# A change to a kernel

A Trainium2 kernel in Tile for eight cores. Each change is traced through the code before it is run; then its result is given, and at the end why.

## The inputs

From the reference program:

~~~python
kernel_name = 'mk_recurrent_d1_jaxref_r4_187eda'
~~~

The reference program's inputs, by name, type and shape, before any split over the cores:

~~~text
L0_attn_x: bfloat16 [2, 2048, 512]
L0_attn_norm_w: bfloat16 [512]
L0_attn_norm_b: bfloat16 [512]
L0_attn_x_proj_w: bfloat16 [256, 512]
L0_attn_dt_proj_w: bfloat16 [512, 128]
L0_attn_dt_proj_b: bfloat16 [512]
L0_attn_A_log: bfloat16 [512, 64]
L0_attn_D_param: bfloat16 [512]
L0_attn_out_proj_w: bfloat16 [512, 512]
L0_ffn_wa: bfloat16 [512, 16]
L0_ffn_rg: bfloat16 [16, 512, 256]
L0_ffn_rgb: bfloat16 [16, 256]
L0_ffn_rw1: bfloat16 [16, 512, 256]
L0_ffn_rb1: bfloat16 [16, 256]
L0_ffn_rw2: bfloat16 [16, 256, 512]
L0_ffn_rb2: bfloat16 [16, 512]
L0_ffn_sg: bfloat16 [2, 512, 256]
L0_ffn_sgb: bfloat16 [2, 256]
L0_ffn_sw1: bfloat16 [2, 512, 256]
L0_ffn_sb1: bfloat16 [2, 256]
L0_ffn_sw2: bfloat16 [2, 256, 512]
L0_ffn_sb2: bfloat16 [2, 512]
~~~

## The kernel

This version passes the check below.

~~~python
import itertools
from concourse import mybir
import concourse.bass as bass
from concourse.masks import make_identity
from concourse.kernels.custom_comms.mesh import tile_mesh_allgather_device, tile_mesh_alltoall_device
F32 = mybir.dt.float32
BF = mybir.dt.bfloat16
AF = mybir.ActivationFunctionType
ALU = mybir.AluOpType
RG = [list(range(8))]
EPS = 1e-5
NT = 16
NR = 4
ND = 5
E_R, E_S = 16, 2
def input_shard_spec():
    own = ("core_b", "hbm")
    return {
        "L0_attn_dt_proj_w": (own, None),
        "L0_attn_dt_proj_b": (own,),
        "L0_attn_A_log": (own, None),
    }
def kernel(tc, ins, outs):
    nc = tc.nc
    V, A, G, T, S = nc.vector, nc.scalar, nc.gpsimd, nc.tensor, nc.sync
    out = outs[0]
    g = {k[3:]: v[tuple(slice(None) for _ in v.shape)] for k, v in ins.items()}
    x = g["attn_x"]
    xf = x.flatten_outer_dims()
    pid = nc.partition_id()
    qoff = (pid % 4) * 128
    brow = (pid // 4) * 2048
    with tc.sbuf_pool(name="const", bufs=1) as cp, \
         tc.sbuf_pool(name="work", bufs=2) as wp, \
         tc.tile_pool(name="dram", bufs=1, space=bass.MemoryType.DRAM) as dp, \
         tc.psum_pool(name="psA", bufs=3) as psA, \
         tc.psum_pool(name="psV", bufs=3) as psV, \
         tc.psum_pool(name="psM", bufs=2) as psM:
        def mtile(shape, dtype=F32):
            return psM.tile(shape, dtype, tag="m", name="m")
        xin = {}
        def front_load(i0, n):
            W = n * 128
            xt = wp.tile([128, 2, 512], BF, name="xt")
            xo = wp.tile([128, 2, 128], BF, name="xo")
            rows = xf[bass.ds(brow + i0 * 128, W), :]
            rowso = xf[bass.ds(brow + i0 * 128, W), bass.ds(qoff, 128)]
            for o in range(2):
                S.dma_start(out=xt[64 * o:64 * o + 64, 0:n, :],
                            in_=rows.rearrange("(n t o) d -> o t n d", t=64, o=2)[o])
            for o in range(2):
                S.dma_start(out=xo[64 * o:64 * o + 64, 0:n, :],
                            in_=rowso.rearrange("(n t o) d -> o t n d", t=64, o=2)[o])
            return xt, xo
        xpw = wp.tile([128, 2, 512], BF, name="xpw", tag="big", bufs=1)
        S.dma_start(out=xpw[:], in_=g["attn_x_proj_w"].rearrange("(a p) d -> p a d", p=128))
        xin[0] = front_load(0, 2)
        A.preload_act_table_set("natural_log_exp_and_others")
        ident = cp.tile([128, 128], BF, name="ident")
        make_identity(nc, ident[:])
        ones = cp.tile([1, 128], BF, name="ones")
        V.memset(ones[:], 1.0)
        al = wp.tile([128, 64], BF, name="al", bufs=1)
        for s_ in range(4):
            S.dma_start(out=al[32 * s_:32 * s_ + 32, :], in_=g["attn_A_log"].rearrange("(h s c) n -> s h c n", h=2, s=4)[s_])
        ae = wp.tile([128, 64], BF, name="ae", bufs=1)
        A.activation(ae[:], al[:], AF.Exp)
        hm = wp.tile([128, 2, 2], F32, name="hm", bufs=1)
        for gh in range(2):
            V.tensor_reduce(hm[:, gh, :], ident[:].rearrange("p (G g h c) -> p g h G c", G=2, g=2, h=2)[:, gh], axis=mybir.AxisListType.XY, op=ALU.add)
        Ast = cp.tile([128, 2, 128], BF, name="Ast")
        for gh in range(2):
            for h in range(2):
                V.tensor_scalar(Ast[:, gh, 64 * h:64 * h + 64], ae[:], hm[:, gh, h:h + 1], -1.0, op0=ALU.mult, op1=ALU.mult)
        selq = cp.tile([64, 2, 128], BF, name="selq")
        G.memset(selq[:], 0.0)
        for h in range(2):
            V.tensor_copy(selq[:, h, h:h + 127:2], ident[0:64, 0:64])
        onec = cp.tile([64, 1], BF, name="onec")
        V.memset(onec[:], 1.0)
        nw = cp.tile([128, 4], BF, name="nw")
        nb = cp.tile([128, 4], BF, name="nb")
        dpar = cp.tile([128, 4], BF, name="dpar")
        for t_, k_ in ((nw, "attn_norm_w"), (nb, "attn_norm_b"), (dpar, "attn_D_param")):
            S.dma_start(out=t_[:], in_=g[k_].rearrange("(k p) -> p k", p=128))
        nwf = cp.tile([128, 4], F32, name="nwf")
        V.tensor_copy(nwf[:], nw[:])
        dparf = cp.tile([128, 4], F32, name="dparf")
        V.tensor_copy(dparf[:], dpar[:])
        wown = cp.tile([128, 128], BF, name="wown")
        bown = cp.tile([128, 128], BF, name="bown")
        wob = wp.tile([128, 2, 128], BF, name="wob", bufs=1)
        dtb = cp.tile([1, 128], BF, name="dtb")
        S.dma_start(out=wob[:, 0, :], in_=g["attn_norm_w"][bass.ds(qoff, 128)].partition_broadcast(128))
        S.dma_start(out=wob[:, 1, :], in_=g["attn_norm_b"][bass.ds(qoff, 128)].partition_broadcast(128))
        def perm(t2):
            return t2.rearrange("p (h s c) -> p s h c", h=2, s=4)
        for t_, k_ in ((wown, 0), (bown, 1)):
            V.tensor_copy(t_[:].rearrange("p (s h c) -> p s h c", s=4, h=2), perm(wob[:, k_, :]))
        S.dma_start(out=dtb[:], in_=g["attn_dt_proj_b"].unsqueeze(0))
        wdr = cp.tile([128, 4, 128], BF, name="wdr")
        wB = cp.tile([128, 4, 64], BF, name="wB")
        wCd = cp.tile([128, 4, 2, 64], BF, name="wCd")
        wBd = cp.tile([128, 4, 2, 64], BF, name="wBd")
        wraw = wp.tile([128, 4, 256], BF, name="wraw", tag="xsT", bufs=1)
        for k in range(4):
            ps = mtile([128, 256], BF)
            for a_ in range(2):
                T.transpose(ps[:, a_ * 128:(a_ + 1) * 128], xpw[:, a_, k * 128:(k + 1) * 128], ident[:])
            V.tensor_copy(wraw[:, k, :], ps[:])
            V.tensor_scalar(wdr[:, k, :], wraw[:, k, 0:128], nwf[:, k:k + 1], None, op0=ALU.mult)
            V.tensor_scalar(wB[:, k, :], wraw[:, k, 128:192], nwf[:, k:k + 1], None, op0=ALU.mult)
            for h in range(2):
                V.tensor_copy(wBd[:, k, h, :], wB[:, k, :])
                V.tensor_scalar(wCd[:, k, h, :], wraw[:, k, 192:256], nwf[:, k:k + 1], None, op0=ALU.mult)
        psb = mtile([128, 512])
        for k in range(4):
            T.matmul(psb[:, 0:1], wraw[:, k, 0:128], nb[:, k:k + 1], start=(k == 0), stop=(k == 3))
        bdr = cp.tile([128, 1], F32, name="bdr")
        V.tensor_copy(bdr[:], psb[:, 0:1])
        bBn = cp.tile([128, 1], F32, name="bBn")
        bCn = cp.tile([128, 1], F32, name="bCn")
        bBbc = cp.tile([1, 64], BF, name="bBbc")
        for j, (dst, lo) in enumerate(((bBn, 128), (bCn, 192))):
            psb = mtile([128, 512])
            for h in range(2):
                for k in range(4):
                    T.matmul(psb[64 * h:64 * h + 64, 0:1], wraw[:, k, lo:lo + 64], nb[:, k:k + 1], start=(k == 0), stop=(k == 3))
            V.tensor_copy(dst[:], psb[:, 0:1])
        psb = mtile([128, 512])
        for k in range(4):
            T.matmul(psb[0:1, 0:64], nb[:, k:k + 1], wraw[:, k, 128:192], start=(k == 0), stop=(k == 3))
        V.tensor_copy(bBbc[:], psb[0:1, 0:64])
        dtw = wp.tile([128, 128], BF, name="dtw", bufs=1)
        S.dma_start(out=dtw[:], in_=g["attn_dt_proj_w"])
        dtwT = cp.tile([128, 128], BF, name="dtwT")
        ps = mtile([128, 128], BF)
        T.transpose(ps[:], dtw[:], ident[:])
        V.tensor_copy(dtwT[:].rearrange("p (s h c) -> p s h c", s=4, h=2), perm(ps[:]))
        dtbp = cp.tile([1, 128], BF, name="dtbp")
        V.tensor_copy(dtbp[:].rearrange("p (s h c) -> p s h c", s=4, h=2), perm(dtb[:]))
        bdD = [dp.tile([2, 64 * 4160], BF, name=f"bdD{i}") for i in range(ND)]
        XD = [dp.tile([2, 8, 17408], BF, name=f"XD{i}") for i in range(ND)]
        bcD = [dp.tile([128, 64], BF, name=f"bcD{i}") for i in range(8)]
        zt = wp.tile([128, 512], BF, name="zt", bufs=1)
        G.memset(zt[:], 0.0)
        def zero_fill(i):
            for e in range(2):
                S.dma_start(out=XD[i][e, :, 0:16384].rearrange("g (p f) -> p g f", p=32),
                            in_=zt[0:32].unsqueeze(1).to_broadcast([32, 8, 512]))
            for h in range(2):
                S.dma_start(out=bdD[i][h, 0:64 * 4096].rearrange("(p a f) -> p a f", p=64, a=8),
                            in_=zt[0:64].unsqueeze(1).to_broadcast([64, 8, 512]))
        NB = 8
        Cw = [[cp.tile([128, 64, 32], BF, name=f"Cw{i}_{o}") for o in range(2)] for i in range(1)]
        B2s = cp.tile([128, NB, 128], BF, name="B2s")
        for i in range(1):
            for o in range(2):
                G.memset(Cw[i][o][:], 0.0)
        G.memset(B2s[:], 0.0)
        Hb = [cp.tile([128, 2 + 4096], BF, name=f"H{i}") for i in range(2)]
        p1 = cp.tile([128, 4096], BF, name="p1")
        for i in range(2):
            G.memset(Hb[i][:, 0:2], 0.0)
        carry0 = cp.tile([128, 2, 16], BF, name="carry0")
        V.memset(carry0[:], 0.0)
        def rstd(var, n, both, nm):
            v1 = wp.tile([128, n], F32, name=nm + "v1")
            V.tensor_scalar(v1[:], var, EPS, None, op0=ALU.add)
            if both:
                rv = wp.tile([128, n], F32, name=nm + "rv")
                V.reciprocal(rv[:], v1[:])
                V.tensor_tensor(rv[:], rv[:], var, op=ALU.mult)
                V.scalar_tensor_tensor(v1[:], rv[:], EPS, v1[:], op0=ALU.add, op1=ALU.mult)
            ln = wp.tile([128, n], F32, name=nm + "ln")
            A.activation(ln[:], v1[:], AF.Ln)
            r = wp.tile([128, n], F32, name=nm + "r")
            A.activation(r[:], ln[:], AF.Exp, scale=-0.5)
            return r
        fr = {}
        def front(i0, n):
            xt, xo = xin.pop(i0) if i0 in xin else front_load(i0, n)
            W = n * 128
            st = wp.tile([128, 4, 6], F32, name="st")
            mv = wp.tile([128, 4, 2], F32, name="mv")
            for j in range(n):
                V.bn_stats(st[:, j, :], xt[:, j, :])
                V.bn_aggr(mv[:, j, :], st[:, j, :])
            yield
            r = rstd(mv[:, 0:n, 1], n, True, "f")
            yield
            xs = xt
            xso = wp.tile([128, 2, 128], BF, name="xso")
            for j in range(n):
                V.tensor_scalar(xs[:, j, :], xt[:, j, :], mv[:, j, 0:1], r[:, j:j + 1], op0=ALU.subtract, op1=ALU.mult)
                V.tensor_scalar(xso[:, j, :].rearrange("p (s h c) -> p s h c", s=4, h=2), perm(xo[:, j, :]), mv[:, j, 0:1], r[:, j:j + 1], op0=ALU.subtract, op1=ALU.mult)
                yield
            G.tensor_tensor(xso[:, 0:n, :], xso[:, 0:n, :], wown[:].unsqueeze(1).to_broadcast([128, n, 128]), op=ALU.mult)
            G.tensor_tensor(xso[:, 0:n, :], xso[:, 0:n, :], bown[:].unsqueeze(1).to_broadcast([128, n, 128]), op=ALU.add)
            xsT = wp.tile([128, 4, 256], BF, name="xsT", bufs=1)
            ps = mtile([128, 4, 256], BF)
            for j in range(n):
                for k in range(4):
                    T.transpose(ps[:, k, j * 128:(j + 1) * 128], xs[:, j, k * 128:(k + 1) * 128], ident[:])
            A.activation(xsT[:, :, 0:W], ps[:, :, 0:W], AF.Copy)
            if i0 >= 2 and i0 + n < NT:
                xin[i0 + n] = front_load(i0 + n, 2)
            yield
            ps = mtile([128, 2, 256])
            Bn = wp.tile([128, 2, 64], BF, name="Bn", bufs=3)
            drT = wp.tile([128, 256], BF, name="drT", bufs=1)
            xf1 = xsT[:].rearrange("p k (n o t) -> p k n o t", n=2, o=2)[:, :, 0:n, 0, :]
            for k in range(4):
                T.matmul(ps[:, 0, 0:W], wdr[:, k, :], xsT[:, k, 0:W], start=(k == 0), stop=(k == 3))
            for k in range(4):
                T.matmul(ps[:, 1, 0:W // 2].rearrange("p (n t) -> p n t", n=n), wBd[:, k, :, :].rearrange("p h n -> p (h n)"), xf1[:, k], start=(k == 0), stop=(k == 3))
            A.activation(drT[:, 0:W], ps[:, 0, 0:W], AF.Identity, bias=bdr[:, 0:1])
            A.activation(Bn[:, 0:n, :], ps[:, 1, 0:W // 2].rearrange("p (n t) -> p n t", n=n), AF.Identity, bias=bBn[:, 0:1])
            yield
            ps = mtile([128, 256])
            for k in range(4):
                T.matmul(ps[:, 0:W], wCd[:, k, :, :].rearrange("p h n -> p (h n)"), xsT[:, k, 0:W], start=(k == 0), stop=(k == 3))
            Cn = wp.tile([128, 256], BF, name="Cn", bufs=3)
            A.activation(Cn[:, 0:W], ps[:, 0:W], AF.Identity, bias=bCn[:, 0:1])
            yield
            psq = mtile([128, 2, 64])
            for j in range(n):
                for k in range(4):
                    for h in range(2):
                        T.matmul(psq[64 * h:64 * h + 64, j, :], xsT[:, k, j * 128 + 64:j * 128 + 128], wB[:, k, :], start=(k == 0), stop=False)
                for h in range(2):
                    T.matmul(psq[64 * h:64 * h + 64, j, :], ones[:, 0:64], bBbc[:], start=False, stop=True)
            b0 = i0 % NB
            for h in range(2):
                A.activation(B2s[64 * h:64 * h + 64, b0:b0 + n, 64 * h:64 * h + 64], psq[64 * h:64 * h + 64, 0:n, :], AF.Copy)
            yield
            bcp = wp.tile([64, 2, 64], BF, name="bcp", bufs=1)
            V.tensor_tensor(bcp[:, 0:n, :], Bn[0:64, 0:n, :], Cn[0:64, 0:W].rearrange("p (n o t) -> p n o t", n=n, o=2)[:, :, 0, :], op=ALU.mult)
            psn = mtile([64, 2])
            for j in range(n):
                T.matmul(psn[:, j:j + 1], bcp[:, j, :], onec[:], start=True, stop=True)
            qs = wp.tile([64, 2], F32, name="qs", bufs=4)
            A.activation(qs[:, 0:n], psn[:, 0:n], AF.Copy)
            yield
            psz = mtile([128, 2, 128])
            for j in range(n):
                T.matmul(psz[:, j, :], drT[:, j * 128:(j + 1) * 128], dtwT[:], start=True, stop=False)
                T.matmul(psz[:, j, :], ones[:], dtbp[:], start=False, stop=True)
            rz = wp.tile([128, 2, 128], F32, name="rz", bufs=1)
            A.activation(rz[:, 0:n, :], psz[:, 0:n, :], AF.Relu)
            nz = wp.tile([128, 2, 128], F32, name="nz", bufs=1)
            A.activation(nz[:, 0:n, :], psz[:, 0:n, :], AF.Abs)
            yield
            A.activation(nz[:, 0:n, :], nz[:, 0:n, :], AF.Exp, scale=-1.0)
            A.activation(nz[:, 0:n, :], nz[:, 0:n, :], AF.Ln, bias=1.0)
            yield
            dt = wp.tile([128, 2, 128], BF, name="dt", bufs=1)
            V.tensor_tensor(dt[:, 0:n, :], rz[:, 0:n, :], nz[:, 0:n, :], op=ALU.add)
            dtx = wp.tile([128, 2, 128], BF, name="dtx", bufs=4)
            V.tensor_tensor(dtx[:, 0:n, :], dt[:, 0:n, :], xso[:, 0:n, :], op=ALU.mult)
            yield
            ps = mtile([128, 2, 192], BF)
            for j in range(n):
                T.transpose(ps[:, j, 0:128], dt[:, j, :], ident[:])
                T.transpose(ps[:, j, 128:192], dtx[0:64, j, :], ident[0:64, 0:64])
            dtD = wp.tile([128, 2, 192], BF, name="dtD")
            A.activation(dtD[:, 0:n, :], ps[:, 0:n, :], AF.Copy)
            for j in range(n):
                i = i0 + j
                S.dma_start(out=bcD[i % 8][:], in_=dtD[:, j, 128:192])
                S.dma_start(out=XD[i % ND][:].rearrange("e g (c w) -> (g c) e w", c=16)[:, :, 0:64],
                            in_=dtD[:, j, 0:128].rearrange("p (e t) -> p e t", e=2))
                for h in range(2):
                    S.dma_start(out=bdD[i % ND][h].rearrange("(t w) -> t w", t=64)[:, 0:64].rearrange("t (s c) -> t s c", s=4),
                                in_=dtx[64:128, j, :].rearrange("p (s h c) -> p h s c", s=4, h=2)[:, h])
                fr[i] = (qs, Bn, Cn, j, B2s[:, b0 + j, :], dtx)
            yield
        ysb_t = {}
        bd_t = {}
        hst = {}
        def fl(t4):
            return t4[:].rearrange("p G c t -> p (G c) t")
        def mine(k):
            return fr[k // 2], 16 * (k % 2)
        def load(i):
            X = wp.tile([128, 2, 1024], BF, name="X", bufs=2)
            for e in range(2):
                S.dma_start(out=X[:, e, :], in_=XD[i % ND][e, :, 0:16384].rearrange("g (c f) -> g c f", c=16))
            bd = wp.tile([128, 64, 64], BF, name="bd", bufs=2)
            for h in range(2):
                S.dma_start(out=bd[64 * h:64 * h + 64].rearrange("p t c -> p (t c)"), in_=bdD[i % ND][h, 0:64 * 4096].rearrange("(p f) -> p f", p=64))
            bd_t[i] = bd, X
        def pre_u1(k):
            i, gh = k // 2, k % 2
            bc = wp.tile([128, 2, 16, 64], BF, name="bc")
            src = bcD[i % 8][:].rearrange("(G r) t -> G r t", G=2)
            for h in range(2):
                r0 = 32 * gh + 16 * h
                S.dma_start(out=bc[64 * h:64 * h + 64].rearrange("p G c t -> p G (c t)"),
                            in_=src[:, r0:r0 + 16, :].rearrange("G r t -> G (r t)").partition_broadcast(64))
            hst.setdefault(k, {})["bc"] = bc
        def do_u1(k):
            qs, Bn, Cn, j, B2, dtx = fr[k // 2]
            bc = hst[k].pop("bc")
            u1 = wp.tile([128, 2, 16, 64], BF, name="u1", bufs=2)
            (V if k < 2 else G).tensor_tensor(fl(u1), fl(bc), Bn[:, j, :].unsqueeze(1).to_broadcast([128, 32, 64]), op=ALU.mult)
            hst.setdefault(k, {})["u1"] = u1
        def expo(k, e, jb):
            i, gh = k // 2, k % 2
            if jb == 0:
                hst.setdefault(k, {})[e] = wp.tile([128, 2, 16, 64], BF, name=f"E{e}", bufs=(1, 1, 2)[e])
            Eo = hst[k][e]
            X = bd_t[i][1]
            xs_ = ((0,), (1,), (0, 1))[e]
            pa = [psA.tile([128, 512], F32, name="pa") for _ in range(2)]
            for n_, o in enumerate(xs_):
                for Gi in range(2):
                    r0 = 64 * Gi
                    T.matmul(pa[Gi][:], Ast[r0:r0 + 64, gh, :], X[r0:r0 + 64, o, jb * 512:(jb + 1) * 512],
                             start=(n_ == 0), stop=(n_ == len(xs_) - 1))
            for Gi in range(2):
                A.activation(Eo[:, Gi, jb * 8:jb * 8 + 8, :].rearrange("p c t -> p (c t)"), pa[Gi][:], AF.Exp)
        def mcorr(k):
            d = hst[k]
            m = wp.tile([128, 2, 16, 64], BF, name="mm", bufs=1)
            V.tensor_tensor(fl(m), fl(d[1]), fl(d["u1"]), op=ALU.mult)
            corr = wp.tile([128, 2, 16], BF, name="corr")
            if k >= 2:
                o0 = 1 + (k % 2) * 2048
                d["cin"] = Hb[(k // 2 - 1) % 2][:, o0:o0 + 2048].rearrange("p (G c t) -> p G c t", G=2, c=16)[:, :, :, 63]
            else:
                d["cin"] = carry0[:]
            V.tensor_tensor(corr[:], d[2][:, :, :, 0], d["cin"], op=ALU.mult)
            V.memset(d[2][:, :, :, 0], 0.0)
            d["m"], d["corr"] = m, corr
        def pvm(k, b8):
            d = hst[k]
            i, gh = k // 2, k % 2
            Gi, jb = b8 // 2, b8 % 2
            js = slice(jb * 8, jb * 8 + 8)
            cb = Gi * 32 + gh * 16 + jb * 8
            pv = psV.tile([128, 8, 64], F32, name="pv")
            T.matmul(pv[:], fr[i][4], bd_t[i][0][:, :, cb:cb + 8].rearrange("p t c -> p c t"), start=True, stop=False)
            T.matmul(pv[:].rearrange("p c t -> p (c t)"), ident[:], d["m"][:, Gi, js, :].rearrange("p c t -> p (c t)"), start=False, stop=False)
            T.matmul(pv[:, :, 0], ident[:], d["corr"][:, Gi, js], start=False, stop=True)
            d["pv", b8] = pv
        def scan(k, b8):
            d = hst[k]
            Gi, jb = b8 // 2, b8 % 2
            o0 = 1 + (k % 2) * 2048 + b8 * 512
            V.tensor_tensor_scan(Hb[k // 2 % 2][:, o0:o0 + 512],
                                 d[2][:, Gi, jb * 8:jb * 8 + 8, :].rearrange("p c t -> p (c t)"),
                                 d.pop(("pv", b8))[:].rearrange("p c t -> p (c t)"), initial=0.0, op0=ALU.mult, op1=ALU.add)
        def p1f(k):
            d = hst[k]
            H = Hb[k // 2 % 2]
            o0 = (k % 2) * 2048
            pk = p1[:, o0:o0 + 2048]
            V.tensor_tensor(pk, d[0][:].rearrange("p G c t -> p (G c t)"), H[:, o0:o0 + 2048], op=ALU.mult)
            V.tensor_tensor(pk.rearrange("p (G c t) -> p G c t", G=2, c=16)[:, :, :, 0], d[0][:, :, :, 0], d["cin"], op=ALU.mult)
            hst.pop(k)
        def ccopy(i):
            qs, Bn, Cn, j, B2, dtx = fr[i]
            for o in range(2):
                for h in range(2):
                    dst = Cw[0][o][64 * h:64 * h + 64].rearrange("p (a t) m -> p a (t m)", a=4)[:, :, h:h + 15 * 34 + 1:34]
                    A.activation(dst, Cn[64 * h:64 * h + 64, j * 128 + 64 * o:j * 128 + 64 * o + 64].rearrange("p (a b) -> p a b", a=4), AF.Copy)
        def contract(i):
            qs, Bn, Cn, j, B2, dtx = fr[i]
            rd = i // 4
            if i % 4 == 0:
                ysb_t[rd] = wp.tile([128, 8, 64], BF, name="ysb", bufs=3)
            Sq = wp.tile([64, 2, 128], BF, name="Sq")
            V.tensor_scalar(Sq[:], selq[:], qs[:, j:j + 1], None, op0=ALU.mult)
            py = mtile([128, 2, 64])
            def at(base, t):
                return base.rearrange("p (gh G c t) -> p G gh c t", gh=2, G=2, c=16)[:, :, :, :, t]
            for o, src in ((1, Hb[i % 2][:, 1:4097]), (0, p1[:])):
                if o == 0:
                    for h in range(2):
                        T.matmul(py[:, 0, :], Sq[:, h, :], dtx[0:64, j, :].rearrange("p (s h c) -> p h s c", s=4, h=2)[:, h],
                                 start=(h == 0), stop=False, skip_group_check=True)
                for b in range(16):
                    for a in range(4):
                        t = a * 16 + b
                        T.matmul(py[32 * a:32 * a + 32, o, :], Cw[0][o][:, t, :], at(src, t),
                                 start=(b == 0 and o == 1), stop=(b == 15), skip_group_check=True)
            A.activation(ysb_t[rd][:, 2 * (i % 4):2 * (i % 4) + 2, :], py[:], AF.Copy)
            if i + 1 < NT:
                ccopy(i + 1)
        LAST = 2 * NT - 1
        def cycle(k):
            if k + 2 <= LAST:
                pre_u1(k + 2)
            scan(k, 0)
            fs()
            if k < LAST:
                expo(k + 1, 2, 0)
            pvm(k, 3)
            scan(k, 1)
            bs()
            if k < LAST:
                expo(k + 1, 2, 1)
            if k > 0 and k % 2 == 0:
                contract(k // 2 - 1)
            scan(k, 2)
            fs()
            expo(k, 0, 0)
            if k + 2 <= LAST:
                do_u1(k + 2)
            if k < LAST:
                mcorr(k + 1)
            bs()
            expo(k, 0, 1)
            if k % 2 and (k + 3) // 2 < NT:
                load((k + 3) // 2)
            scan(k, 3)
            fs()
            if k + 2 <= LAST:
                expo(k + 2, 1, 0)
            if k < LAST:
                pvm(k + 1, 0)
            bs()
            if k < LAST:
                pvm(k + 1, 1)
            if k + 2 <= LAST:
                expo(k + 2, 1, 1)
            p1f(k)
            fs()
            if k < LAST:
                pvm(k + 1, 2)
            bs()
        xown = cp.tile([128, 4, 512], BF, name="xown")
        xn1 = cp.tile([128, 4, 512], BF, name="xn1")
        xn1T = cp.tile([128, 4, 512], BF, name="xn1T")
        gt = cp.tile([128, 4, 512], BF, name="gt")
        def ffn():
            for rd in range(NR):
                for bb in range(2):
                    S.dma_start(out=xown[64 * bb:64 * bb + 64, rd, :],
                                in_=xf[bass.DynSlice(bb * 2048 + rd * 512 + (pid // 2) * 128 + pid % 2, 64, 2), :])
            st = wp.tile([128, 4, 6], F32, name="st")
            mv = wp.tile([128, 4, 2], F32, name="mv")
            for j in range(4):
                V.bn_stats(st[:, j, :], xown[:, j, :])
                V.bn_aggr(mv[:, j, :], st[:, j, :])
            r = rstd(mv[:, :, 1], 4, False, "o")
            for j in range(4):
                V.tensor_scalar(xn1[:, j, :], xown[:, j, :], mv[:, j, 0:1], r[:, j:j + 1], op0=ALU.subtract, op1=ALU.mult)
                ps = mtile([128, 4, 128], BF)
                for k in range(4):
                    T.transpose(ps[:, k, :], xn1[:, j, k * 128:(k + 1) * 128], ident[:])
                A.activation(xn1T[:, :, j * 128:(j + 1) * 128], ps[:], AF.Copy)
                yield
            wa = wp.tile([128, 4, 16], BF, name="wa", bufs=1)
            S.dma_start(out=wa[:], in_=g["ffn_wa"].rearrange("(k p) e -> p k e", p=128))
            psl = mtile([128, 4, 16])
            for j in range(4):
                for k in range(4):
                    T.matmul(psl[:, j, :], xn1T[:, k, j * 128:(j + 1) * 128], wa[:, k, :], start=(k == 0), stop=(k == 3))
            aff = wp.tile([128, 4, 16], F32, name="aff", bufs=1)
            A.activation(aff[:], psl[:], AF.Exp, scale=-1.0)
            V.tensor_scalar(aff[:], aff[:], 1.0, None, op0=ALU.add)
            V.reciprocal(aff[:], aff[:])
            yield
            comb = wp.tile([128, 4, 18], BF, name="comb", bufs=1)
            V.memset(comb[:], 1.0)
            oh = wp.tile([128, 2, 4, 16], BF, name="oh", bufs=1)
            ohs = wp.tile([128, 4, 16], BF, name="ohs", bufs=1)
            for j in range(4):
                m8 = wp.tile([128, 8], F32, name="m8")
                V.max(m8[:], aff[:, j, :])
                ssum = wp.tile([128, 1], F32, name="ssum")
                V.tensor_tensor(ssum[:], m8[:, 0:1], m8[:, 1:2], op=ALU.add)
                V.reciprocal(ssum[:], ssum[:])
                V.tensor_scalar(c12[:, j, :], m8[:, 0:2], ssum[:, 0:1], None, op0=ALU.mult)
                i8 = wp.tile([128, 8], mybir.dt.uint32, name="i8")
                V.max_index(i8[:], m8[:], aff[:, j, :])
                i8f = wp.tile([128, 2], F32, name="i8f")
                V.tensor_copy(i8f[:], i8[:, 0:2])
                for o in range(2):
                    V.tensor_scalar(oh[:, o, j, :], iot[:], i8f[:, o:o + 1], None, op0=ALU.is_equal)
                V.tensor_scalar(comb[:, j, 0:16], oh[:, 0, j, :], c12[:, j, 0:1], None, op0=ALU.mult)
                V.scalar_tensor_tensor(comb[:, j, 0:16], oh[:, 1, j, :], c12[:, j, 1:2], comb[:, j, 0:16], op0=ALU.mult, op1=ALU.add)
                if j % 2:
                    yield
            V.tensor_tensor(ohs[:], oh[:, 0], oh[:, 1], op=ALU.add)
            psp = mtile([128, 5, 16])
            for j in range(4):
                for jj in range(j + 1):
                    T.matmul(psp[:, j, :], (tri if jj == j else ones128)[:], ohs[:, jj, :], start=(jj == 0), stop=(jj == j))
            for jj in range(4):
                T.matmul(psp[:, 4, :], ones128[:], ohs[:, jj, :], start=(jj == 0), stop=(jj == 3))
            base = wp.tile([128, 5, 16], F32, name="base", bufs=1)
            V.tensor_copy(base[:], psp[:])
            V.tensor_tensor(base[:, 0:4, :], base[:, 0:4, :], iot512[:].unsqueeze(1).to_broadcast([128, 4, 16]), op=ALU.add)
            yield
            dstf = wp.tile([128, 2, 4], F32, name="dstf", bufs=1)
            for o in range(2):
                sel = wp.tile([128, 4, 16], F32, name="sel")
                V.tensor_tensor(sel[:], oh[:, o], base[:, 0:4, :], op=ALU.mult)
                V.tensor_reduce(dstf[:, o, :], sel[:], axis=mybir.AxisListType.X, op=ALU.add)
            V.tensor_copy(dsti[:], dstf[:])
            cntf = wp.tile([128, 1], F32, name="cntf", bufs=1)
            V.tensor_reduce(cntf[:], base[:, 4, :], axis=mybir.AxisListType.X, op=ALU.max)
            V.tensor_copy(cnti[:], cntf[:])
            for j in range(4):
                yield
                scatter(j)
            yield
            ps = mtile([18, 512], BF)
            for j in range(4):
                T.transpose(ps[:, j * 128:(j + 1) * 128], comb[:, j, :], ident[:])
            A.activation(combT[:], ps[:], AF.Copy)
            yield
            gbr = wp.tile([36, 128], BF, name="gbr", bufs=1)
            b1r = wp.tile([36, 128], BF, name="b1r", bufs=1)
            for t_, dst, rn, sn in ((gbr, gbt, "ffn_rgb", "ffn_sgb"), (b1r, b1t, "ffn_rb1", "ffn_sb1")):
                S.dma_start(out=t_[0:32, :], in_=g[rn].rearrange("e (a f) -> (e a) f", a=2))
                S.dma_start(out=t_[32:36, :], in_=g[sn].rearrange("e (a f) -> (e a) f", a=2))
                ps = mtile([128, 36], BF)
                T.transpose(ps[:], t_[:], ident[0:36, 0:36])
                A.activation(dst[:].rearrange("p e a -> p (e a)"), ps[:], AF.Copy)
            S.dma_start(out=b2[0:16, :], in_=g["ffn_rb2"])
            S.dma_start(out=b2[16:18, :], in_=g["ffn_sb2"])
            yield
        CAP = 512
        def scatter(j):
            for o in range(2):
                G.indirect_dma_start(out=Xd[:, :], out_offset=bass.IndirectOffsetOnAxis(ap=dsti[:, o, j:j + 1], axis=0),
                                     in_=xn1[:, j, :], in_offset=None)
        def zero_rows(lo, n, ees=(0, 4, 8, 12)):
            for ee in ees:
                S.dma_start(out=Xd[ee * CAP:(ee + 4) * CAP, :].rearrange("(e r) d -> r e d", e=4)[lo:lo + n],
                            in_=zt[:].unsqueeze(1).to_broadcast([128, 4, 512]))
        Xd = dp.tile([16 * CAP, 512], BF, name="Xd")
        Od = dp.tile([16 * CAP, 512], BF, name="Od")
        iot = cp.tile([128, 16], F32, name="iot")
        G.iota(iot[:], pattern=[[1, 16]], base=0, channel_multiplier=0, allow_small_or_imprecise_dtypes=True)
        iot512 = cp.tile([128, 16], F32, name="iot512")
        G.iota(iot512[:], pattern=[[CAP, 16]], base=0, channel_multiplier=0, allow_small_or_imprecise_dtypes=True)
        ones128 = cp.tile([128, 128], BF, name="ones128")
        V.memset(ones128[:], 1.0)
        tri = cp.tile([128, 128], BF, name="tri")
        G.affine_select(out=tri[:], in_=ones128[:], pattern=[[1, 128]], compare_op=ALU.is_gt, fill=0.0, base=0, channel_multiplier=-1)
        c12 = cp.tile([128, 4, 2], F32, name="c12")
        dsti = cp.tile([128, 2, 4], mybir.dt.uint32, name="dsti")
        cnti = cp.tile([128, 1], mybir.dt.uint32, name="cnti")
        combT = cp.tile([18, 512], BF, name="combT")
        gbt = cp.tile([128, 18, 2], F32, name="gbt")
        b1t = cp.tile([128, 18, 2], F32, name="b1t")
        b2 = cp.tile([18, 512], BF, name="b2")
        acc = cp.tile([128, 4, 512], F32, name="acc")
        def wload(e):
            rg, r1, ee = (g["ffn_rg"], g["ffn_rw1"], e) if e < 16 else (g["ffn_sg"], g["ffn_sw1"], e - 16)
            wg = wp.tile([128, 4, 256], BF, name="wg")
            w1 = wp.tile([128, 4, 256], BF, name="w1")
            S.dma_start(out=wg[:], in_=rg[ee].rearrange("(k p) f -> p k f", p=128))
            S.dma_start(out=w1[:], in_=r1[ee].rearrange("(k p) f -> p k f", p=128))
            return wg, w1
        def w2load(e):
            r2, ee = (g["ffn_rw2"], e) if e < 16 else (g["ffn_sw2"], e - 16)
            w2 = wp.tile([128, 2, 512], BF, name="w2", bufs=3)
            S.dma_start(out=w2[:], in_=r2[ee].rearrange("(a p) d -> p a d", p=128))
            return w2
        def xload(e, ch):
            xe = wp.tile([128, 512], BF, name="xe")
            S.dma_start(out=xe[:], in_=Xd[e * CAP + ch * 128:e * CAP + ch * 128 + 128, :])
            return xe
        def pre_routed(e, ws, xe, gp, hp):
            xeT = wp.tile([128, 4, 128], BF, name="xeT")
            ps = mtile([128, 4, 128], BF)
            for k in range(4):
                T.transpose(ps[:, k, :], xe[:, k * 128:(k + 1) * 128], ident[:])
            A.activation(xeT[:], ps[:], AF.Copy)
            yield
            pg = mtile([128, 4, 128])
            for w in range(2):
                for a in range(2):
                    for k in range(4):
                        T.matmul(pg[:, 2 * w + a, :], ws[w][:, k, a * 128:(a + 1) * 128], xeT[:, k, :], start=(k == 0), stop=(k == 3))
            for w, b_, d_ in ((0, gbt, gp), (1, b1t, hp)):
                for a in range(2):
                    A.activation(d_[:, a, :], pg[:, 2 * w + a, :], AF.Identity, bias=b_[:, e, a:a + 1])
            yield
        def pre_shared(e, ws, gp, hp):
            for w_, b_, d_ in ((ws[0], gbt, gp), (ws[1], b1t, hp)):
                for a in range(2):
                    pg = mtile([128, 512])
                    for k in range(4):
                        T.matmul(pg[:], w_[:, k, a * 128:(a + 1) * 128], xn1T[:, k, :], start=(k == 0), stop=(k == 3))
                    A.activation(d_[:, a, :], pg[:], AF.Identity, bias=b_[:, e, a:a + 1])
                    yield
        def out_routed(e, ch, y, w2):
            po = mtile([128, 512])
            for a in range(2):
                T.matmul(po[:], y[:, a, :], w2[:, a, :], start=(a == 0), stop=(a == 1))
            ob = wp.tile([128, 512], BF, name="ob")
            A.activation(ob[:], po[:], AF.Copy)
            S.dma_start(out=Od[e * CAP + ch * 128:e * CAP + ch * 128 + 128, :], in_=ob[:])
            yield
        def moe():
            ws = wload(16)
            for ph in range(2):
                es = [16, 17, 0, 1, 2, 3] if ph == 0 else list(range(4, 16))
                yh = wp.tile([128, 2, 3072], BF, name="yh", tag="big", bufs=1)
                view = {}
                off = 0
                for e in es:
                    n = 1024 if e >= 16 else 256
                    view[e] = [yh[:, q, off:off + n].rearrange("p (a t) -> p a t", a=2) for q in range(2)]
                    off += n
                xe = xload(es[0], 0) if es[0] < 16 else None
                for n_, e in enumerate(es):
                    nxt = es[n_ + 1] if n_ + 1 < len(es) else (4 if ph == 0 else None)
                    wn = wload(nxt) if nxt is not None else None
                    xn = xload(nxt, 0) if nxt is not None and nxt < 16 and n_ + 1 < len(es) else None
                    if e >= 16:
                        yield from pre_shared(e, ws, *view[e])
                    else:
                        yield from pre_routed(e, ws, xe, *view[e])
                    ws, xe = wn, xn
                A.activation(yh[:, 0, :], yh[:, 0, :], AF.Gelu)
                if ph == 1:
                    overflow()
                A.preload_act_table_set("natural_log_exp_and_others")
                w2n = w2load(es[0])
                w2s = []
                for n_, e in enumerate(es):
                    gp, hp = view[e]
                    V.tensor_tensor(gp, gp, hp, op=ALU.mult)
                    if n_ == 0:
                        yield
                        yield
                    w2, w2n = w2n, (w2load(es[n_ + 1]) if n_ + 1 < len(es) else None)
                    if e >= 16:
                        w2s.append(w2)
                        if e == 17:
                            yield
                            for j in range(4):
                                for hf in range(2):
                                    cs = slice(hf * 256, hf * 256 + 256)
                                    ts = slice(j * 128, j * 128 + 128)
                                    po = mtile([128, 256])
                                    T.matmul(po[:], ident[:], xn1[:, j, cs], start=True, stop=False)
                                    T.matmul(po[:], combT[:, ts], b2[:, cs], start=False, stop=False)
                                    for q in range(2):
                                        for a in range(2):
                                            T.matmul(po[:], view[16 + q][0][:, a, ts], w2s[q][:, a, cs], start=False, stop=(q == 1 and a == 1))
                                    A.activation(acc[:, j, cs], po[:], AF.Copy)
                                    yield
                    else:
                        yield from out_routed(e, 0, gp, w2)
        def overflow():
            cnt = nc.values_load(cnti[0:1, 0:1], min_val=0, max_val=512)
            with tc.If(cnt > 128):
                for ch in range(1, CAP // 128):
                    zero_rows(ch * 128, 128)
                for j in range(4):
                    scatter(j)
                for ch in range(1, CAP // 128):
                    for e in range(16):
                        yo = wp.tile([128, 2, 2, 128], BF, name="yo", bufs=1)
                        for _ in pre_routed(e, wload(e), xload(e, ch), yo[:, 0], yo[:, 1]):
                            pass
                        A.activation(yo[:, 0], yo[:, 0], AF.Gelu)
                        V.tensor_tensor(yo[:, 0], yo[:, 0], yo[:, 1], op=ALU.mult)
                        for _ in out_routed(e, ch, yo[:, 0], w2load(e)):
                            pass
        def ffn_gate():
            gts = []
            def gather(j):
                gs = []
                for o in range(2):
                    gg = wp.tile([128, 512], BF, name=f"gg{o}")
                    G.indirect_dma_start(out=gg[:], out_offset=None, in_=Od[:, :],
                                         in_offset=bass.IndirectOffsetOnAxis(ap=dsti[:, o, j:j + 1], axis=0))
                    gs.append(gg)
                gts.append(gs)
            gather(0)
            gather(1)
            for _ in range(5):
                yield
            for j in range(4):
                for o in range(2):
                    V.scalar_tensor_tensor(acc[:, j, :], gts[j][o][:], c12[:, j, o:o + 1], acc[:, j, :], op0=ALU.mult, op1=ALU.add)
                if j + 2 < 4:
                    gather(j + 2)
                yield
                ex = wp.tile([128, 512], F32, name="ex", bufs=1)
                A.activation(ex[:], acc[:, j, :], AF.Exp, scale=-1.0)
                A.activation(ex[:], ex[:], AF.Ln, bias=1.0)
                A.activation(ex[:], ex[:], AF.Exp, scale=-1.0)
                yield
                V.tensor_tensor(gt[:, j, :], acc[:, j, :], ex[:], op=ALU.mult)
                yield
        WoTp = cp.tile([128, 4, 512], BF, name="WoTp")
        WoTD = cp.tile([128, 4, 512], BF, name="WoTD")
        def prep_out():
            wo = wp.tile([128, 4, 512], BF, name="wo", tag="big", bufs=1)
            S.dma_start(out=wo[:], in_=g["attn_out_proj_w"].rearrange("(a p) d -> p a d", p=128))
            for k in range(4):
                ps = mtile([128, 4, 128], BF)
                for a in range(4):
                    T.transpose(ps[:, a, :], wo[:, a, k * 128:(k + 1) * 128], ident[:])
                V.tensor_scalar(WoTD[:, k, :], ps[:].rearrange("p a o -> p (a o)"), dparf[:, k:k + 1], None, op0=ALU.mult)
                yield
            for qp in range(2):
                for h in range(2):
                    ps = mtile([128, 4, 128], BF)
                    for a in range(4):
                        for q2 in range(2):
                            d0 = (2 * qp + q2) * 128 + h * 64
                            T.transpose(ps[64 * q2:64 * q2 + 64, a, :], wo[:, a, d0:d0 + 64], ident[:])
                    V.tensor_copy(WoTp[:, qp * 2 + h, :], ps[:].rearrange("p a o -> p (a o)"))
                    yield
        def xd_part(rd, po):
            for k in range(4):
                T.matmul(po[:], xn1T[:, k, rd * 128:(rd + 1) * 128], WoTD[:, k, :], start=(k == 0), stop=False, skip_group_check=True)
            return po
        def finish(rd):
            ys = ysb_t.pop(rd)
            yr = wp.tile([128, 8, 64], BF, name="yr")
            tile_mesh_alltoall_device(tc, yr[:], ys[:], replica_groups=RG)
            for _ in range(8):
                yield
            if rd == NR - 1:
                po = xd_part(rd, psV.tile([128, 512], F32, name="po", tag="pv"))
            yT = wp.tile([128, 4, 128], BF, name="yT")
            ps = mtile([128, 4, 128], BF)
            for rp in range(4):
                T.transpose(ps[:, rp, :], yr[:, 2 * rp:2 * rp + 2, :].rearrange("p r c -> p (r c)"), ident[:])
            V.tensor_copy(yT[:], ps[:])
            yield
            if rd < NR - 1:
                po = xd_part(rd, mtile([128, 512]))
            for bb in range(2):
                for qp in range(2):
                    for h in range(2):
                        lhs = yT[:, bb * 2 + qp, :].rearrange("p (t h) -> p h t", h=2)[:, h, :]
                        T.matmul(po[64 * bb:64 * bb + 64, :], lhs, WoTp[:, qp * 2 + h, :], start=False, stop=(qp == 1 and h == 1), skip_group_check=True)
            yield
            sg = wp.tile([128, 512], F32, name="sg", tag="ex", bufs=1)
            V.tensor_tensor(sg[:], po[:], gt[:, rd, :], op=ALU.mult)
            res = wp.tile([128, 512], BF, name="res")
            V.tensor_tensor(res[:], sg[:], xown[:, rd, :], op=ALU.add)
            allr = wp.tile([128, 8, 512], BF, name="allr", tag="big", bufs=1)
            tile_mesh_allgather_device(tc, allr[:], res[:], "R p f -> S p R f", replica_groups=RG)
            if rd < NR - 1:
                for _ in range(6):
                    yield
            for bb in range(2):
                S.dma_start(out=out[bb, rd * 512:(rd + 1) * 512, :].rearrange("(tt t o) d -> t tt o d", t=64, o=2),
                            in_=allr[64 * bb:64 * bb + 64].rearrange("p (tt o) d -> p tt o d", o=2))
        def back():
            for ee in range(0, 16, 4):
                zero_rows(0, 128, (ee,))
                yield
            yield from ffn()
            yield from prep_out()
            yield from moe()
            yield from ffn_gate()
            for rd in range(NR):
                while done[0] < 8 * rd + 8:
                    yield
                yield from finish(rd)
        def fronts():
            for i0 in range(4, NT, 2):
                if i0 < ND:
                    for i in range(i0, min(i0 + 2, ND)):
                        zero_fill(i)
                yield from front(i0, 2)
                while done[0] < 2 * i0 - 8:
                    waiting[0] = True
                    yield
                waiting[0] = False
            waiting[0] = True
            while True:
                yield
        done = [-1]
        waiting = [False]
        fq, bq = fronts(), back()
        def fs():
            next(fq)
            if waiting[0]:
                next(bq, None)
        def bs():
            next(bq, None)
        def need(i):
            while i < NT and i not in fr:
                next(fq)
        f0 = front(0, 2)
        next(f0)
        xin[2] = front_load(2, 2)
        zero_fill(0)
        zero_fill(1)
        for _ in f0:
            pass
        load(0)
        pre_u1(0)
        pre_u1(1)
        do_u1(0)
        do_u1(1)
        zero_fill(2)
        zero_fill(3)
        f1 = front(2, 2)
        fq = itertools.chain(f1, fq)
        with tc.manual_schedule(engines={mybir.EngineType.PE, mybir.EngineType.Activation, mybir.EngineType.DVE, mybir.EngineType.SP, mybir.EngineType.Pool}):
            for k, e in ((0, 1), (0, 2), (1, 1)):
                for jb in range(2):
                    expo(k, e, jb)
                    next(fq)
                if (k, e) == (0, 2):
                    mcorr(0)
            ccopy(0)
            for b8 in range(3):
                pvm(0, b8)
            load(1)
            for k in range(2 * NT):
                if k > 0:
                    need(k // 2 + 1 + k % 2)
                cycle(k)
                done[0] = k
            contract(NT - 1)
            done[0] = 2 * NT
            for _ in bq:
                pass
~~~

## The check

Each version is built for the chip and then run in the instruction-level simulator with its race detector on. The run must end, and the outputs must be finite and agree with the reference within bounds. A version can fail by a data race, a semaphore race, a deadlock, NaN or inf, wrong values, a read of memory that it has not written, or a refusal by the build. The simulator fills memory that was never written with NaN and refuses most reads of bytes that still belong to an earlier tile. Tile gives a tile its slot at its first write; tiles of one tag take their slots in the order in which the code first writes them, while other ready work may be reordered; a deadlock over slots is found when the kernel is built.

## Change 1, to the kernel above

~~~diff
--- before.py
+++ after.py
@@ -33,8 +33,8 @@
     with tc.sbuf_pool(name="const", bufs=1) as cp, \
          tc.sbuf_pool(name="work", bufs=2) as wp, \
          tc.tile_pool(name="dram", bufs=1, space=bass.MemoryType.DRAM) as dp, \
-         tc.psum_pool(name="psA", bufs=3) as psA, \
-         tc.psum_pool(name="psV", bufs=3) as psV, \
+         tc.psum_pool(name="psA", bufs=2) as psA, \
+         tc.psum_pool(name="psV", bufs=2) as psV, \
          tc.psum_pool(name="psM", bufs=2) as psM:
         def mtile(shape, dtype=F32):
             return psM.tile(shape, dtype, tag="m", name="m")
@@ -195,8 +195,6 @@
                 V.tensor_scalar(xs[:, j, :], xt[:, j, :], mv[:, j, 0:1], r[:, j:j + 1], op0=ALU.subtract, op1=ALU.mult)
                 V.tensor_scalar(xso[:, j, :].rearrange("p (s h c) -> p s h c", s=4, h=2), perm(xo[:, j, :]), mv[:, j, 0:1], r[:, j:j + 1], op0=ALU.subtract, op1=ALU.mult)
                 yield
-            G.tensor_tensor(xso[:, 0:n, :], xso[:, 0:n, :], wown[:].unsqueeze(1).to_broadcast([128, n, 128]), op=ALU.mult)
-            G.tensor_tensor(xso[:, 0:n, :], xso[:, 0:n, :], bown[:].unsqueeze(1).to_broadcast([128, n, 128]), op=ALU.add)
             xsT = wp.tile([128, 4, 256], BF, name="xsT", bufs=1)
             ps = mtile([128, 4, 256], BF)
             for j in range(n):
@@ -217,6 +215,8 @@
             A.activation(drT[:, 0:W], ps[:, 0, 0:W], AF.Identity, bias=bdr[:, 0:1])
             A.activation(Bn[:, 0:n, :], ps[:, 1, 0:W // 2].rearrange("p (n t) -> p n t", n=n), AF.Identity, bias=bBn[:, 0:1])
             yield
+            G.tensor_tensor(xso[:, 0:n, :], xso[:, 0:n, :], wown[:].unsqueeze(1).to_broadcast([128, n, 128]), op=ALU.mult)
+            G.tensor_tensor(xso[:, 0:n, :], xso[:, 0:n, :], bown[:].unsqueeze(1).to_broadcast([128, n, 128]), op=ALU.add)
             ps = mtile([128, 256])
             for k in range(4):
                 T.matmul(ps[:, 0:W], wCd[:, k, :, :].rearrange("p h n -> p (h n)"), xsT[:, k, 0:W], start=(k == 0), stop=(k == 3))
@@ -312,14 +312,13 @@
             Eo = hst[k][e]
             X = bd_t[i][1]
             xs_ = ((0,), (1,), (0, 1))[e]
-            pa = [psA.tile([128, 512], F32, name="pa") for _ in range(2)]
+            pa = psA.tile([128, 2, 512], F32, name="pa")
             for n_, o in enumerate(xs_):
                 for Gi in range(2):
                     r0 = 64 * Gi
-                    T.matmul(pa[Gi][:], Ast[r0:r0 + 64, gh, :], X[r0:r0 + 64, o, jb * 512:(jb + 1) * 512],
+                    T.matmul(pa[:, Gi, :], Ast[r0:r0 + 64, gh, :], X[r0:r0 + 64, o, jb * 512:(jb + 1) * 512],
                              start=(n_ == 0), stop=(n_ == len(xs_) - 1))
-            for Gi in range(2):
-                A.activation(Eo[:, Gi, jb * 8:jb * 8 + 8, :].rearrange("p c t -> p (c t)"), pa[Gi][:], AF.Exp)
+            A.activation(Eo[:, :, jb * 8:jb * 8 + 8, :].rearrange("p G c t -> p G (c t)"), pa[:], AF.Exp)
         def mcorr(k):
             d = hst[k]
             m = wp.tile([128, 2, 16, 64], BF, name="mm", bufs=1)
@@ -369,7 +368,7 @@
             qs, Bn, Cn, j, B2, dtx = fr[i]
             rd = i // 4
             if i % 4 == 0:
-                ysb_t[rd] = wp.tile([128, 8, 64], BF, name="ysb", bufs=3)
+                ysb_t[rd] = wp.tile([128, 8, 64], BF, name="ysb", bufs=4)
             Sq = wp.tile([64, 2, 128], BF, name="Sq")
             V.tensor_scalar(Sq[:], selq[:], qs[:, j:j + 1], None, op0=ALU.mult)
             py = mtile([128, 2, 64])
@@ -393,11 +392,12 @@
             if k + 2 <= LAST:
                 pre_u1(k + 2)
             scan(k, 0)
+            pvm(k, 2)
             fs()
             if k < LAST:
                 expo(k + 1, 2, 0)
+            scan(k, 1)
             pvm(k, 3)
-            scan(k, 1)
             bs()
             if k < LAST:
                 expo(k + 1, 2, 1)
@@ -414,21 +414,19 @@
             expo(k, 0, 1)
             if k % 2 and (k + 3) // 2 < NT:
                 load((k + 3) // 2)
+            if k < LAST:
+                pvm(k + 1, 0)
             scan(k, 3)
             fs()
             if k + 2 <= LAST:
                 expo(k + 2, 1, 0)
             if k < LAST:
-                pvm(k + 1, 0)
+                pvm(k + 1, 1)
             bs()
-            if k < LAST:
-                pvm(k + 1, 1)
             if k + 2 <= LAST:
                 expo(k + 2, 1, 1)
             p1f(k)
             fs()
-            if k < LAST:
-                pvm(k + 1, 2)
             bs()
         xown = cp.tile([128, 4, 512], BF, name="xown")
         xn1 = cp.tile([128, 4, 512], BF, name="xn1")
@@ -504,9 +502,6 @@
             cntf = wp.tile([128, 1], F32, name="cntf", bufs=1)
             V.tensor_reduce(cntf[:], base[:, 4, :], axis=mybir.AxisListType.X, op=ALU.max)
             V.tensor_copy(cnti[:], cntf[:])
-            for j in range(4):
-                yield
-                scatter(j)
             yield
             ps = mtile([18, 512], BF)
             for j in range(4):
@@ -523,6 +518,9 @@
                 A.activation(dst[:].rearrange("p e a -> p (e a)"), ps[:], AF.Copy)
             S.dma_start(out=b2[0:16, :], in_=g["ffn_rb2"])
             S.dma_start(out=b2[16:18, :], in_=g["ffn_sb2"])
+            for j in range(4):
+                yield
+                scatter(j)
             yield
         CAP = 512
         def scatter(j):
@@ -624,15 +622,15 @@
                 if ph == 1:
                     overflow()
                 A.preload_act_table_set("natural_log_exp_and_others")
-                w2n = w2load(es[0])
+                w2q = [w2load(es[0]), w2load(es[1])]
                 w2s = []
+                for _ in range(3):
+                    yield
                 for n_, e in enumerate(es):
                     gp, hp = view[e]
                     V.tensor_tensor(gp, gp, hp, op=ALU.mult)
-                    if n_ == 0:
-                        yield
-                        yield
-                    w2, w2n = w2n, (w2load(es[n_ + 1]) if n_ + 1 < len(es) else None)
+                    yield
+                    w2 = w2q.pop(0)
                     if e >= 16:
                         w2s.append(w2)
                         if e == 17:
@@ -651,6 +649,8 @@
                                     yield
                     else:
                         yield from out_routed(e, 0, gp, w2)
+                    if n_ + 2 < len(es):
+                        w2q.append(w2load(es[n_ + 2]))
         def overflow():
             cnt = nc.values_load(cnti[0:1, 0:1], min_val=0, max_val=512)
             with tc.If(cnt > 128):
@@ -677,20 +677,23 @@
                                          in_offset=bass.IndirectOffsetOnAxis(ap=dsti[:, o, j:j + 1], axis=0))
                     gs.append(gg)
                 gts.append(gs)
+            for _ in range(6):
+                yield
             gather(0)
+            yield
             gather(1)
             for _ in range(5):
                 yield
             for j in range(4):
                 for o in range(2):
                     V.scalar_tensor_tensor(acc[:, j, :], gts[j][o][:], c12[:, j, o:o + 1], acc[:, j, :], op0=ALU.mult, op1=ALU.add)
-                if j + 2 < 4:
-                    gather(j + 2)
                 yield
                 ex = wp.tile([128, 512], F32, name="ex", bufs=1)
                 A.activation(ex[:], acc[:, j, :], AF.Exp, scale=-1.0)
                 A.activation(ex[:], ex[:], AF.Ln, bias=1.0)
                 A.activation(ex[:], ex[:], AF.Exp, scale=-1.0)
+                if j + 2 < 4:
+                    gather(j + 2)
                 yield
                 V.tensor_tensor(gt[:, j, :], acc[:, j, :], ex[:], op=ALU.mult)
                 yield
@@ -720,7 +723,7 @@
             return po
         def finish(rd):
             ys = ysb_t.pop(rd)
-            yr = wp.tile([128, 8, 64], BF, name="yr")
+            yr = wp.tile([128, 8, 64], BF, name="yr", bufs=1)
             tile_mesh_alltoall_device(tc, yr[:], ys[:], replica_groups=RG)
             for _ in range(8):
                 yield
@@ -813,7 +816,7 @@
                 if (k, e) == (0, 2):
                     mcorr(0)
             ccopy(0)
-            for b8 in range(3):
+            for b8 in range(2):
                 pvm(0, b8)
             load(1)
             for k in range(2 * NT):
~~~

### Trace

**Step 1. Inventory.**
- Pools: `psA` and `psV` go from 3 buffers to 2, and `psM` stays at 2.
- `front`: the two Pool ops on `xso` move down past two yields.
- `expo`: one `[128, 2, 512]` F32 tile `pa` replaces two one-bank tiles, and one Exp replaces two.
- `contract`: `ysb` goes from 3 buffers to 4.
- `cycle` and prologue: every `pvm` except `pvm(k, 3)` shifts by a place, `pvm(k, 3)` now follows `scan(k, 1)`, and the prologue issues two `pvm` instead of three.
- `ffn`: the four scatters go after the `b2` loads.
- `moe`: a two-deep list `w2q` replaces `w2n`, and yields are added.
- `ffn_gate`: six yields come before `gather(0)`, one separates the first two gathers, and the later gathers come after the Exp chain.
- `finish`: `yr` goes from 2 buffers to 1.

**Step 2. PSUM space.** A `pa` tile has 2·512·4 = 4096 bytes per partition, which is two banks. Two buffers take 4 banks, `psV` takes 2 and `psM` takes 2. The sum is 8, exactly the eight banks that exist.

**Step 3. Is the two-bank `pa` legal?** Each matmul writes `pa[:, Gi, :]`, which is 512 fp32 values or one whole bank, so the one-bank limit on an output holds. For e=2 the order is Gi=0 start, Gi=1 start, Gi=0 stop, Gi=1 stop. The Trainium skill's PSUM page says a `first_mm` clears only the bank containing its output, so the second start leaves the first group's bits alone. The operands start at partitions 0 and 64, which are different row tiles. They write different banks, so the row-tile collision does not arise.

The Exp reads `pa[:]` over 2·512 columns. The skill's advanced-details page says one instruction may read several PSUM banks, and 1024 elements is below the 4K PSUM limit of ScalarE. The output `Eo[:, :, jb*8:jb*8+8, :]` becomes `p G (c t)` with shape 128, 2, 512. Its inner run is contiguous, because 8·64 elements follow each other, and the G step is 1024. The input has the same shape and order. Values equal the old pair of activations.

**Step 4. `psA` slots.** Each `expo` call writes one `pa` and reads it before returning. Call n+2 needs the Exp of call n, which lies earlier in code. No later instruction is required for a release, so two slots suffice.

**Step 5. `psV` slots by hand.** The prologue writes pv(0,0) in slot 0 and pv(0,1) in slot 1. In cycle 0, `scan(0,0)` frees slot 0 and `pvm(0,2)` takes it. `scan(0,1)` frees slot 1 and `pvm(0,3)` takes it. `scan(0,2)` frees slot 0, then `pvm(1,0)` takes it ahead of `scan(0,3)`. `scan(0,3)` frees slot 1 and `pvm(1,1)` takes it. Cycle 1 starts in the same state as cycle 0.

A middle cycle such as k=15 repeats this. At k=31 the `k < LAST` guards skip the next pair, and all four scans still find their entry. Would any `pvm` need a release that is issued after it? In every case above the freeing scan is quoted before it. The `po` tile with tag "pv" is written in `finish(3)`, which waits for `done` to reach 32. By then all scans are issued.

**Step 6. Operands of the moved `pvm`.** `pvm(k+1,0)` reads `d["m"]`, `d["corr"]`, `bd_t` and `fr`. `mcorr(k+1)` is earlier in the same cycle, after `do_u1`. For k=1, `pvm(2,0)` uses `bd_t[1]`, loaded by `load(1)` in the prologue.

Could the single `mm` buffer be overwritten too early? `mcorr(k+1)` writes it after `scan(k,2)`, and the last reader of the old one, `pvm(k,3)`, now stands after `scan(k,1)`, still earlier. For `bd`, `load((k+3)//2)` at k=1 brings block 2 into block 0's slot. `pvm(1,3)` and `expo(1,0,1)` are the last readers of block 0 and both precede it.

**Step 7. Scan data.** `mcorr` zeroes column 0 of `d[2]` before `scan(k+1, ...)`. The carry is in `corr`, which reads the previous block of the same `gh`, written in cycle k-1. The moves do not touch that order.

**Step 8. `xso`.** Its writer is the tensor_scalar loop, and its only reader is `dtx`, several yields below the new place. The two Pool ops are in place, and all operands are in SBUF. Pool partitions match between the two, so each core rereads only its own partitions. Two buffers cover it, since fronts run one after another.

**Step 9. Scatter.** It needs `dsti` and `xn1`, both complete, and writes `Xd`. The first reader is `xload(0, 0)` inside `moe`, after `ffn` and `prep_out` in the same generator. Zeroing of the rows precedes `ffn`. The move therefore stays between writer and reader.

**Step 10. `w2q` with three slots.** Phase 0 has es = 16, 17, 0, 1, 2, 3. Before the loop 16 and 17 are loaded. n_=0 pops 16, keeps it in `w2s`, then loads 0: three live. n_=1 pops 17, issues all the matmuls over `w2s[0]` and `w2s[1]`, and only then loads 1 into 16's slot. n_=2 uses 0 and loads 2 into 17's slot. n_=3 uses 1 and loads 3 into 0's slot. n_=4 and 5 load nothing. Two initial loads plus four make six pops, so the list ends empty.

Phase 1 has 12 entries: 2+10 loads. `overflow()` makes its own `w2load` calls before the pair is loaded, when no `w2` is awaited. The `view[e]` products are formed before their use.

**Step 11. Gathers.** `gg0` and `gg1` have two slots. `gather(2)` is issued after both accumulations for j=0, and `gts[2]` is first used at j=2. `gather(3)` follows j=1 likewise. All `Od` writes precede in `back`.

**Step 12. `ysb` and `yr`.** One `ysb` has 1024 bytes per partition, and so has one `yr`: +1024 and -1024, no net growth. With four `ysb` buffers each round owns one, so the later `finish(0)` cannot hold up `contract(12)`.

Could a peer write the single `yr` while it is still read? `finish` calls run in sequence, and the transposes of `yr` are issued before the next all-to-all. The handshake between cores sits in `tile_mesh_alltoall_device`, whose lines are left out. The kernel's own `allr` has a single slot filled by the same family of calls, but that only suggests the handshake exists. Within a core, Tile orders the reuse.

**Step 13. Extra yields.** `back` advances more slowly, yet `for _ in bq: pass` drains it. Each `finish(rd)` still waits for `done >= 8*rd+8`, by which time `contract(4*rd+3)` has run. The fs and bs calls per cycle remain four each, so front pacing and the `XD` reuse distance stay.

**Step 14. Weighing.** No failing line was found. The riskiest new access is the Exp over two banks of `pa`, which is closed by the 4+2+2 bank sum and the bank-wide zero region. Second comes `pvm(k+1, 0)` before `scan(k, 3)`, closed by `scan(k, 2)` releasing the slot. What remains is the unseen all-to-all handshake over one `yr`. The forecast is that the version passes.

Verdict before the run: it passes the check (chance of passing: 88 in 100).

### Result

The version passed the check.

## Why change 1 passed

A near version deadlocked:

~~~text
concourse.bass_interp.DeadlockException: Deadlock detected!
Tile ysb_8093 (needed by I-8227, InstActivation from kernel.py::387) is waiting for a slot of tag 'ysb' (without tag= or offset=, a tile's tag is its name) of pool 'work' (bufs=3); all of that tag's slots are held by ysb_2676, ysb_4316, ysb_927.
Tile pa_8270 (needed by I-8271, InstMatmult from kernel.py::319) is waiting for a slot of tag 'pa' (without tag= or offset=, a tile's tag is its name) of pool 'psA' (bufs=2); all of that tag's slots are held by pa_8236, pa_8259.
[cut]
~~~

From that version to this one:

~~~diff
--- before.py
+++ after.py
@@ -369,5 +369,5 @@
             rd = i // 4
             if i % 4 == 0:
-                ysb_t[rd] = wp.tile([128, 8, 64], BF, name="ysb", bufs=3)
+                ysb_t[rd] = wp.tile([128, 8, 64], BF, name="ysb", bufs=4)
             Sq = wp.tile([64, 2, 128], BF, name="Sq")
             V.tensor_scalar(Sq[:], selq[:], qs[:, j:j + 1], None, op0=ALU.mult)
@@ -724,5 +724,5 @@
         def finish(rd):
             ys = ysb_t.pop(rd)
-            yr = wp.tile([128, 8, 64], BF, name="yr")
+            yr = wp.tile([128, 8, 64], BF, name="yr", bufs=1)
             tile_mesh_alltoall_device(tc, yr[:], ys[:], replica_groups=RG)
             for _ in range(8):
~~~

The riskiest place is the fourth `ysb` tile. With NT = 16 and `if i % 4 == 0`, `contract` makes four tiles, at i = 0, 4, 8 and 12. The fourth is first written by the `A.activation(ysb_t[rd]...` of `contract(12)`, issued in cycle 26. A slot is freed only when the all-to-all in `finish(0)` has read its tile, and `back` reaches `finish(0)` only after `ffn`, `prep_out`, `moe` and `ffn_gate`.

Change 1 adds 27 yields before that point: 7 and 13 in the two `moe` phases, 7 in `ffn_gate`. `bufs=4` gives each round its own slot, so `contract(12)` waits for no release.

The near version kept `bufs=3`. Its message says the `ysb` tile needed by an InstActivation waits while three others hold every slot. Under `tc.manual_schedule` the code's order stands. By count, `back` has been stepped 128 times when cycle 26 issues `contract(12)`, and the all-to-all of `finish(0)` comes only at step 141, in cycle 27, so it stands behind the blocked activation. The `pa` wait is likely its consequence: the Exps that free `pa` queue behind the same activation. The unchanged kernel had three slots too; its shorter `back` issued that all-to-all at step 114, in cycle 24, ahead of `contract(12)`.

The rule, from the message and the check's text: a tile takes its slot at its first write, and under `tc.manual_schedule` a release that waits for work queued behind that write cannot free it. The build finds this, so the near version gives no program.

The trace in hindsight. Step 12 decided it: "With four `ysb` buffers each round owns one", so `contract(12)` needs no release from `finish(0)`. Step 13 noticed that "`back` advances more slowly" but did not count the 27 added yields or link them to the three-slot case. Recounted: 4+2+2 PSUM banks, 1024 bytes for each `ysb` and `yr`, 2+10 loads in phase 1, four `fs` and four `bs` calls a cycle.

Step 12 rested on left-out lines for the all-to-all handshake over the single `yr`. The simulator run with its race detector reported nothing there; on a chip it is not run.

To carry over. When yields are added to a generator interleaved under a manual schedule, count the tiles of each tag that are first written before the delayed generator issues the read that frees the oldest one, and compare with that tag's `bufs`.
